# Attention score path of the second layer moved from two-bank PSUM pairs to single-bank tiles, with score and weight passes issued in bursts of four and the filler schedule re-cut to match

A Trainium2 kernel in Tile, reviewed for correctness before it was run.

## The reference

~~~python
import numpy as np
import jax
import jax.numpy as jnp
def _softmax(x, axis=-1):
    return jax.nn.softmax(x, axis=axis)
def _gelu(x):
    return jax.nn.gelu(x, approximate=True)
def _silu(x):
    return jax.nn.silu(x)
def _sigmoid(x):
    return jax.nn.sigmoid(x)
def _layernorm(x, axis=-1, eps=1e-05):
    m = jnp.mean(x, axis=axis, keepdims=True)
    v = jnp.var(x, axis=axis, keepdims=True)
    return (x - m) / jnp.sqrt(v + eps)
def _scatter_add(tgt, idx, src, axis=0):
    return tgt.at[idx].add(src)
def _segment_sum(src, seg, n):
    return jax.ops.segment_sum(src, seg, n)
kernel_name = 'mk_prb_d2_jaxref_r8_9c1601'
def setup_inputs(seed: int=0):
    np.random.seed(seed)
    _w = jnp.asarray
    def _L0_attn_setup():
        import jax, jax.numpy as jnp
        import numpy as np
        HID = 256
        HEADS = 16
        HD = HID // HEADS
        EPS = 1e-06
        def _heads(x, b, s):
            return x.reshape(b, s, HEADS, HD).transpose(0, 2, 1, 3)
        key = jax.random.key(seed)
        ks = jax.random.split(key, 9)
        s = 1.0 / np.sqrt(HID)
        return {'hidden_states': jax.random.normal(ks[0], (4, 512, HID), jnp.float32), 'q_w': jax.random.normal(ks[1], (HID, HID), jnp.float32) * s, 'q_b': jnp.zeros((HID,), jnp.float32), 'k_w': jax.random.normal(ks[2], (HID, HID), jnp.float32) * s, 'k_b': jnp.zeros((HID,), jnp.float32), 'v_w': jax.random.normal(ks[3], (HID, HID), jnp.float32) * s, 'v_b': jnp.zeros((HID,), jnp.float32), 'o_w': jax.random.normal(ks[4], (HID, HID), jnp.float32) * s, 'o_b': jnp.zeros((HID,), jnp.float32)}
    _L0_attn_in = _L0_attn_setup()
    def _L0_ffn_setup():
        import jax, jax.numpy as jnp
        import numpy as np
        D_MODEL = 256
        D_EXPERT = 1024
        EPS = 1e-08
        def ternary_quant(w):
            scale = jnp.mean(jnp.abs(w)) + EPS
            q = jnp.clip(jnp.round(w / scale), -1.0, 1.0) * scale
            return w + jax.lax.stop_gradient(q - w)
        key = jax.random.key(seed)
        k_x, k_up, k_gate, k_down = jax.random.split(key, 4)
        std_in = 1.0 / np.sqrt(D_MODEL)
        std_exp = 1.0 / np.sqrt(D_EXPERT)
        return {'x': jax.random.normal(k_x, (4, 256, D_MODEL), dtype=jnp.float32), 'W_up': jax.random.normal(k_up, (D_EXPERT, D_MODEL), dtype=jnp.float32) * std_in, 'W_gate': jax.random.normal(k_gate, (D_EXPERT, D_MODEL), dtype=jnp.float32) * std_in, 'W_down': jax.random.normal(k_down, (D_MODEL, D_EXPERT), dtype=jnp.float32) * std_exp}
    _L0_ffn_in = _L0_ffn_setup()
    def _L1_attn_setup():
        import jax, jax.numpy as jnp
        import numpy as np
        EMBED_DIM = 256
        NUM_HEADS = 16
        HEAD_DIM = EMBED_DIM // NUM_HEADS
        BASE = 10000.0
        def rotate_half(x):
            half = x.shape[-1] // 2
            x1, x2 = (x[..., :half], x[..., half:])
            return jnp.concatenate([-x2, x1], axis=-1)
        def apply_rope(x, base=BASE):
            S, Dh = (x.shape[-2], x.shape[-1])
            inv_freq = 1.0 / base ** (jnp.arange(0, Dh, 2, dtype=jnp.float32) / Dh)
            t = jnp.arange(S, dtype=jnp.float32)
            freqs = jnp.einsum('i,j->ij', t, inv_freq)
            emb = jnp.concatenate([freqs, freqs], axis=-1)
            return x * jnp.cos(emb) + rotate_half(x) * jnp.sin(emb)
        key = jax.random.key(seed)
        ks = jax.random.split(key, 9)
        B, S, D = (2, 256, EMBED_DIM)
        xavier = lambda k, shape: jax.random.uniform(k, shape, jnp.float32, -1.0, 1.0) * float(np.sqrt(6.0 / (shape[0] + shape[1])))
        return {'x': jax.random.normal(ks[0], (B, S, D), jnp.float32), 'q_w': xavier(ks[1], (D, D)), 'k_w': xavier(ks[2], (D, D)), 'v_w': xavier(ks[3], (D, D)), 'q_b': jnp.zeros((D,), jnp.float32), 'k_b': jnp.zeros((D,), jnp.float32), 'v_b': jnp.zeros((D,), jnp.float32), 'out_w': xavier(ks[4], (D, D)), 'out_b': jnp.zeros((D,), jnp.float32)}
    _L1_attn_in = _L1_attn_setup()
    def _L1_ffn_setup():
        import jax, jax.numpy as jnp
        import numpy as np
        HIDDEN = 256
        INTER = 1024
        SCALE = 64.0
        def fwht(x):
            orig_shape = x.shape
            n = orig_shape[-1]
            x = x.reshape(-1, n)
            h = 1
            while h < n:
                x = x.reshape(-1, n // (2 * h), 2, h)
                a, b = (x[:, :, 0, :], x[:, :, 1, :])
                x = jnp.stack([a + b, a - b], axis=2).reshape(-1, n)
                h *= 2
            return (x / jnp.sqrt(jnp.asarray(n, x.dtype))).reshape(orig_shape)
        key = jax.random.key(seed)
        ks = jax.random.split(key, 8)
        inp = jax.random.normal(ks[0], (4, 256, HIDDEN), dtype=jnp.float32)
        SU_ug = jnp.where(jax.random.bernoulli(ks[1], 0.5, (HIDDEN,)), 1.0, -1.0).astype(jnp.float32)
        SU_dp = jnp.where(jax.random.bernoulli(ks[2], 0.5, (INTER,)), 1.0, -1.0).astype(jnp.float32)
        Wscale_ug = jax.random.uniform(ks[3], (2 * INTER,), jnp.float32, 0.5, 1.5)
        Wscale_dp = jax.random.uniform(ks[4], (HIDDEN,), jnp.float32, 0.5, 1.5)
        W_up = jax.random.normal(ks[5], (INTER, HIDDEN), dtype=jnp.float32) * 0.02
        W_gate = jax.random.normal(ks[6], (INTER, HIDDEN), dtype=jnp.float32) * 0.02
        W_down = jax.random.normal(ks[7], (HIDDEN, INTER), dtype=jnp.float32) * 0.02
        return {'input': inp, 'SU_ug': SU_ug, 'SU_dp': SU_dp, 'Wscale_ug': Wscale_ug, 'Wscale_dp': Wscale_dp, 'W_up': W_up, 'W_gate': W_gate, 'W_down': W_down}
    _L1_ffn_in = _L1_ffn_setup()
    _d = {'L0_attn_hidden_states': _L0_attn_in['hidden_states'], 'L0_attn_q_w': _L0_attn_in['q_w'], 'L0_attn_q_b': _L0_attn_in['q_b'], 'L0_attn_k_w': _L0_attn_in['k_w'], 'L0_attn_k_b': _L0_attn_in['k_b'], 'L0_attn_v_w': _L0_attn_in['v_w'], 'L0_attn_v_b': _L0_attn_in['v_b'], 'L0_attn_o_w': _L0_attn_in['o_w'], 'L0_attn_o_b': _L0_attn_in['o_b'], 'L0_ffn_W_up': _L0_ffn_in['W_up'], 'L0_ffn_W_gate': _L0_ffn_in['W_gate'], 'L0_ffn_W_down': _L0_ffn_in['W_down'], 'L1_attn_q_w': _L1_attn_in['q_w'], 'L1_attn_k_w': _L1_attn_in['k_w'], 'L1_attn_v_w': _L1_attn_in['v_w'], 'L1_attn_q_b': _L1_attn_in['q_b'], 'L1_attn_k_b': _L1_attn_in['k_b'], 'L1_attn_v_b': _L1_attn_in['v_b'], 'L1_attn_out_w': _L1_attn_in['out_w'], 'L1_attn_out_b': _L1_attn_in['out_b'], 'L1_ffn_SU_ug': _L1_ffn_in['SU_ug'], 'L1_ffn_SU_dp': _L1_ffn_in['SU_dp'], 'L1_ffn_Wscale_ug': _L1_ffn_in['Wscale_ug'], 'L1_ffn_Wscale_dp': _L1_ffn_in['Wscale_dp'], 'L1_ffn_W_up': _L1_ffn_in['W_up'], 'L1_ffn_W_gate': _L1_ffn_in['W_gate'], 'L1_ffn_W_down': _L1_ffn_in['W_down']}
    _x0 = _d['L0_attn_hidden_states']
    _d['L0_attn_hidden_states'] = jax.random.normal(jax.random.fold_in(jax.random.key(seed), 1), (2, 1024, 256), dtype=_x0.dtype)
    del _x0
    return _d
def reference(L0_attn_hidden_states, L0_attn_q_w, L0_attn_q_b, L0_attn_k_w, L0_attn_k_b, L0_attn_v_w, L0_attn_v_b, L0_attn_o_w, L0_attn_o_b, L0_ffn_W_up, L0_ffn_W_gate, L0_ffn_W_down, L1_attn_q_w, L1_attn_k_w, L1_attn_v_w, L1_attn_q_b, L1_attn_k_b, L1_attn_v_b, L1_attn_out_w, L1_attn_out_b, L1_ffn_SU_ug, L1_ffn_SU_dp, L1_ffn_Wscale_ug, L1_ffn_Wscale_dp, L1_ffn_W_up, L1_ffn_W_gate, L1_ffn_W_down):
    def _L0_attn_ref(hidden_states, q_w, q_b, k_w, k_b, v_w, v_b, o_w, o_b):
        import jax, jax.numpy as jnp
        import numpy as np
        HID = 256
        HEADS = 16
        HD = HID // HEADS
        EPS = 1e-06
        def _heads(x, b, s):
            return x.reshape(b, s, HEADS, HD).transpose(0, 2, 1, 3)
        b, s, _ = hidden_states.shape
        q = _heads(hidden_states @ q_w.T + q_b, b, s)
        k = _heads(hidden_states @ k_w.T + k_b, b, s)
        v = _heads(hidden_states @ v_w.T + v_b, b, s)
        qp = jax.nn.elu(q) + 1.0
        kp = jax.nn.elu(k) + 1.0
        kv = jnp.einsum('bhsd,bhse->bhde', kp, v)
        z = jnp.einsum('bhsd,bhd->bhs', qp, kp.sum(axis=2))[..., None]
        attn = jnp.einsum('bhsd,bhde->bhse', qp, kv) / (z + EPS)
        out = attn.transpose(0, 2, 1, 3).reshape(b, s, HID)
        return out @ o_w.T + o_b
    def _L0_ffn_ref(x, W_up, W_gate, W_down):
        import jax, jax.numpy as jnp
        import numpy as np
        D_MODEL = 256
        D_EXPERT = 1024
        EPS = 1e-08
        def ternary_quant(w):
            scale = jnp.mean(jnp.abs(w)) + EPS
            q = jnp.clip(jnp.round(w / scale), -1.0, 1.0) * scale
            return w + jax.lax.stop_gradient(q - w)
        wu = ternary_quant(W_up)
        wg = ternary_quant(W_gate)
        wd = ternary_quant(W_down)
        up = jnp.einsum('bsd,ed->bse', x, wu)
        gate = jnp.einsum('bsd,ed->bse', x, wg)
        hidden = jax.nn.silu(up) * gate
        return jnp.einsum('bse,de->bsd', hidden, wd)
    def _L1_attn_ref(x, q_w, k_w, v_w, q_b, k_b, v_b, out_w, out_b):
        import jax, jax.numpy as jnp
        import numpy as np
        EMBED_DIM = 256
        NUM_HEADS = 16
        HEAD_DIM = EMBED_DIM // NUM_HEADS
        BASE = 10000.0
        def rotate_half(x):
            half = x.shape[-1] // 2
            x1, x2 = (x[..., :half], x[..., half:])
            return jnp.concatenate([-x2, x1], axis=-1)
        def apply_rope(x, base=BASE):
            S, Dh = (x.shape[-2], x.shape[-1])
            inv_freq = 1.0 / base ** (jnp.arange(0, Dh, 2, dtype=jnp.float32) / Dh)
            t = jnp.arange(S, dtype=jnp.float32)
            freqs = jnp.einsum('i,j->ij', t, inv_freq)
            emb = jnp.concatenate([freqs, freqs], axis=-1)
            return x * jnp.cos(emb) + rotate_half(x) * jnp.sin(emb)
        B, S, D = x.shape
        H, Dh = (NUM_HEADS, HEAD_DIM)
        scaling = Dh ** (-0.5)
        q = (x @ q_w.T + q_b).reshape(B, S, H, Dh).transpose(0, 2, 1, 3)
        k = (x @ k_w.T + k_b).reshape(B, S, H, Dh).transpose(0, 2, 1, 3)
        v = (x @ v_w.T + v_b).reshape(B, S, H, Dh).transpose(0, 2, 1, 3)
        q = apply_rope(q)
        k = apply_rope(k)
        attn = jnp.einsum('bhqd,bhkd->bhqk', q, k) * scaling
        probs = jax.nn.softmax(attn, axis=-1)
        out = jnp.einsum('bhqk,bhkd->bhqd', probs, v)
        out = out.transpose(0, 2, 1, 3).reshape(B, S, D)
        return out @ out_w.T + out_b
    def _L1_ffn_ref(input, SU_ug, SU_dp, Wscale_ug, Wscale_dp, W_up, W_gate, W_down):
        import jax, jax.numpy as jnp
        import numpy as np
        HIDDEN = 256
        INTER = 1024
        SCALE = 64.0
        def fwht(x):
            orig_shape = x.shape
            n = orig_shape[-1]
            x = x.reshape(-1, n)
            h = 1
            while h < n:
                x = x.reshape(-1, n // (2 * h), 2, h)
                a, b = (x[:, :, 0, :], x[:, :, 1, :])
                x = jnp.stack([a + b, a - b], axis=2).reshape(-1, n)
                h *= 2
            return (x / jnp.sqrt(jnp.asarray(n, x.dtype))).reshape(orig_shape)
        n = SU_ug.shape[0]
        x = input.reshape(-1, n)
        x = fwht(x * SU_ug) / SCALE
        x_up = x @ W_up.T * (Wscale_ug[:INTER] * SCALE)
        x_gate = x @ W_gate.T * (Wscale_ug[INTER:] * SCALE)
        x = jax.nn.silu(x_gate) * x_up
        x = fwht(x * SU_dp) / SCALE
        x = x @ W_down.T * (Wscale_dp * SCALE)
        return x.reshape(input.shape)
    x = L0_attn_hidden_states
    xn = _layernorm(x, axis=-1)
    x = x + _L0_attn_ref(xn, L0_attn_q_w, L0_attn_q_b, L0_attn_k_w, L0_attn_k_b, L0_attn_v_w, L0_attn_v_b, L0_attn_o_w, L0_attn_o_b) + _L0_ffn_ref(xn, L0_ffn_W_up, L0_ffn_W_gate, L0_ffn_W_down)
    xn = _layernorm(x, axis=-1)
    x = x + _L1_attn_ref(xn, L1_attn_q_w, L1_attn_k_w, L1_attn_v_w, L1_attn_q_b, L1_attn_k_b, L1_attn_v_b, L1_attn_out_w, L1_attn_out_b) + _L1_ffn_ref(xn, L1_ffn_SU_ug, L1_ffn_SU_dp, L1_ffn_Wscale_ug, L1_ffn_Wscale_dp, L1_ffn_W_up, L1_ffn_W_gate, L1_ffn_W_down)
    return x
_drawn_inputs = setup_inputs
def setup_inputs(seed=0):
    import zlib
    import numpy as np
    out = dict(_drawn_inputs(seed))
    spreads = {'L0_attn_q_b': (0.0, 2.0),
     'L0_attn_k_b': (0.0, 2.0),
     'L0_attn_v_b': (0.0, 0.1),
     'L0_attn_o_b': (0.0, 0.1),
     'L1_attn_q_b': (0.0, 2.0),
     'L1_attn_k_b': (0.0, 2.0),
     'L1_attn_v_b': (0.0, 0.378),
     'L1_attn_out_b': (0.0, 0.405)}
    factors = {'L0_attn_q_w': 7.63,
     'L0_attn_k_w': 3.182,
     'L1_ffn_Wscale_ug': 4.163,
     'L1_ffn_Wscale_dp': 5.791}
    for name, (base, spread) in spreads.items():
        noise = np.random.default_rng([zlib.crc32(name.encode()), seed]).standard_normal(out[name].shape)
        drawn = base * np.exp(spread * noise) if base else spread * noise
        out[name] = jnp.asarray(drawn.astype(out[name].dtype))
    for name, factor in factors.items():
        out[name] = (out[name] * factor).astype(out[name].dtype)
    return out
~~~

## The kernel before

This version passed the check below.

~~~python
from contextlib import ExitStack
import numpy as np
import concourse.bacc as bacc
import concourse.bass as bass
import concourse.tile as tile
from concourse import mybir
from concourse._compat import with_exitstack
from concourse.bass_utils import run_bass_kernel_spmd
from concourse.masks import make_identity
F32 = mybir.dt.float32
AF = mybir.ActivationFunctionType
ALU = mybir.AluOpType
AX = mybir.AxisListType
PSUM = bass.MemoryType.PSUM
PE = mybir.EngineType.PE
P = 128
B, S, D = 2, 1024, 256
NH, HD = 16, 16
E = 1024
NB = E // P
C = 512
NC = B * S // C
CT = C // P
BT = S // P
F = 256
HS = 32
VW = HD + 1
NG = 4
LN_EPS = 1e-5
Z_EPS = 1e-6
T_EPS = 1e-8
COL = 4 / 2400
TR = 2 / 2400
@with_exitstack
def tile_two_layers(ctx: ExitStack, tc: tile.TileContext, a: dict, out: bass.AP):
    nc = tc.nc
    x_d = a["x"].rearrange("(t p) d -> p t d", p=P)
    out_d = out.rearrange("(t p) d -> p t d", p=P)
    const = ctx.enter_context(tc.tile_pool(name="const", bufs=1))
    small = ctx.enter_context(tc.tile_pool(name="small", bufs=4))
    ps = ctx.enter_context(tc.tile_pool(name="ps", bufs=1, space=PSUM))
    def pair(name):
        return ps.tile([P, 2, C], F32, tag="pair", name=name, bufs=2)
    def bank(name):
        return ps.tile([P, C], F32, tag="bank", name=name, bufs=3)
    po = ps.tile([P, C], F32, tag="po", name="po")
    nc.vector.memset(po, 0.0)
    def load(pool, name, view, shape, tag=None):
        t = pool.tile(list(shape), F32, tag=tag or name, name=name)
        nc.sync.dma_start(out=t, in_=view)
        return t
    def load_w(pool, name, k, n, tag=None):
        return load(pool, name, a[name].rearrange("(k p) n -> p k n", p=P), [P, k // P, n], tag)
    def load_row(pool, name, n):
        return load(pool, name, a[name].partition_broadcast(P), [P, n])
    xc = []
    for c in range(NC):
        t = const.tile([P, CT, D], F32, tag=f"x{c}", name=f"x{c}")
        nc.sync.dma_start(out=t, in_=x_d[:, c * CT : (c + 1) * CT, :])
        xc.append(t)
    xnT = [const.tile([P, 2, C], F32, tag=f"xnT{c}", name=f"xnT{c}") for c in range(NC)]
    ident = const.tile([P, P], F32, tag="ident", name="ident")
    make_identity(nc, ident)
    eps = const.tile([P, 1], F32, tag="eps", name="eps")
    nc.vector.memset(eps, LN_EPS)
    ones = const.tile([P, P], F32, tag="ones", name="ones")
    nc.vector.memset(ones, 1.0)
    def mm(out_, pairs):
        for i, (lhsT, rhs) in enumerate(pairs):
            nc.tensor.matmul(out_, lhsT=lhsT, rhs=rhs, start=(i == 0), stop=(i == len(pairs) - 1))
    def norm_T(pool, src, dst):
        stats = small.tile([P, CT, 6], F32, tag="stats", name="stats")
        mv = small.tile([P, CT, 2], F32, tag="mv", name="mv")
        for j in range(CT):
            nc.vector.bn_stats(stats[:, j, :], src[:, j, :])
            nc.vector.bn_aggr(mv[:, j, :], stats[:, j, :])
        rstd = small.tile([P, CT], F32, tag="rstd", name="rstd")
        nc.scalar.activation(rstd, mv[:, :, 1], AF.Sqrt, bias=eps)
        nc.vector.reciprocal(rstd, rstd)
        xn = pool.tile([P, CT, D], F32, tag="stage", name="xn")
        for j in range(CT):
            nc.vector.tensor_scalar(
                xn[:, j, :], src[:, j, :], mv[:, j, 0:1], rstd[:, j : j + 1], ALU.subtract, ALU.mult
            )
        for k in range(2):
            pt = bank("pt")
            for j in range(CT):
                nc.tensor.transpose(pt[:, j * P : (j + 1) * P], xn[:, j, k * P : (k + 1) * P], ident)
            nc.vector.tensor_copy(dst[:, k, :], pt)
            yield CT * P * TR
    def ffn(cc, first, second, half_scale, scale, down):
        c, at = divmod(cc * F, C)
        hid = []
        for e in range(NB):
            cols = slice(e * P, (e + 1) * P)
            pug = bank("pug").rearrange("p (w n) -> p w n", w=2)
            for w, weight in enumerate((first, second)):
                for k in range(2):
                    nc.tensor.matmul(
                        pug[:, w, :],
                        lhsT=weight[:, k, cols],
                        rhs=xnT[c][:, k, at : at + F],
                        start=(k == 0),
                        stop=(k == 1),
                    )
                    if (w, k) != (1, 1):
                        yield F * COL
            act = const.tile([P, F], F32, tag="act", name="act", bufs=3)
            nc.scalar.activation(act, pug[:, 0, :], AF.Tanh, scale=half_scale(e))
            nc.vector.scalar_tensor_tensor(act, act, 1.0, pug[:, 0, :], ALU.add, ALU.mult)
            h = const.tile([P, F], F32, tag="hid", name="hid", bufs=12)
            nc.vector.scalar_tensor_tensor(h, pug[:, 1, :], scale(e), act, ALU.mult, ALU.mult)
            hid.append(h)
            yield F * COL
        for j in range(F // P):
            t = at // P + j
            cols = slice(j * P, (j + 1) * P)
            py = bank("py")[:, 0:D]
            for e in range(NB):
                nc.tensor.matmul(py, lhsT=hid[e][:, cols], rhs=down[:, e, :], start=(e == 0), stop=(e == NB - 1))
                if e < NB - 1:
                    yield D * COL
            nc.vector.tensor_add(xc[c][:, t, :], py, xc[c][:, t, :])
            yield D * COL
    def run(gen):
        for _ in gen:
            pass
    wqkv = load_w(const, "wqkvT1", D, 3 * D)
    qkvb = load_row(const, "qkvb1", 3 * D)
    wo1 = load_w(const, "woT1", D, D)
    ob1 = load_row(const, "ob1", D)
    trig = load(const, "trig", a["trig"], [P, BT, 2, HD // 2])
    l0 = ExitStack()
    w0 = l0.enter_context(tc.tile_pool(name="w0", bufs=1))
    sb = l0.enter_context(tc.tile_pool(name="sa", bufs=2))
    wq = load_w(w0, "wqT0", D, D)
    wkv = load_w(w0, "wkvT0", D, 2 * D)
    qb = load(w0, "qb0", a["qb0"], [P, 2])
    kvb = load_row(w0, "kvb0", 2 * D)
    mask = load(w0, "mask", a["mask"], [P, P + 8])
    wo = load_w(w0, "woT0", D, D)
    ob = load_row(w0, "ob0", D)
    tern = {
        n: load_w(const, n, k, m, tag=t)
        for n, k, m, t in (("wuT0", D, E, "wA"), ("wgT0", D, E, "wB"), ("wdT0", E, D, "wC"))
    }
    ws_ug = load(const, "ws_ug", a["ws_ug"], [P, 2 * NB])
    su_half = const.tile([P, 1], F32, tag="su_half", name="su_half")
    sgd = const.tile([P, 1], F32, tag="sgd", name="sgd")
    for c in range(NC):
        run(norm_T(sb, xc[c], xnT[c]))
    for b in range(B):
        qT0 = []
        kp = sb.tile([P, BT, D], F32, tag="kp", name="kp", bufs=1)
        va0 = sb.tile([P, BT, 2, P + 8], F32, tag="va0", name="va0")
        nc.gpsimd.memset(va0[:, :, :, P:], 1.0)
        chunks = range(b * NC // B, (b + 1) * NC // B)
        for c in chunks:
            q = sb.tile([P, 2, C], F32, tag="q", name="q", bufs=3)
            pq = pair("pq")
            for m in range(2):
                mm(pq[:, m, :], [(wq[:, k, m * P : (m + 1) * P], xnT[c][:, k, :]) for k in range(2)])
                r = sb.tile([P, C], F32, tag="r", name="r")
                nc.scalar.activation(r, pq[:, m, :], AF.Relu, bias=qb[:, m : m + 1])
                t = sb.tile([P, C], F32, tag="t", name="t")
                nc.vector.tensor_scalar(t, pq[:, m, :], qb[:, m : m + 1], 0.0, ALU.add, ALU.min)
                nc.scalar.activation(t, t, AF.Exp)
                nc.gpsimd.tensor_tensor(q[:, m, :], r, t, ALU.add)
            qT0.append(q)
            kc = sb.tile([P, CT, D], F32, tag="kc", name="kc")
            i0 = c * CT - b * BT
            for j in range(0, CT, 2):
                pkv = pair("pkv")
                for i in range(2):
                    cols = slice((j + i) * P, (j + i + 1) * P)
                    mm(pkv[:, i, :], [(xnT[c][:, k, cols], wkv[:, k, :]) for k in range(2)])
                    nc.vector.tensor_add(kc[:, j + i, :], pkv[:, i, 0:D], kvb[:, 0:D])
                    nc.vector.tensor_add(
                        va0[:, i0 + j + i, :, 0:P],
                        pkv[:, i, D:].rearrange("p (g d) -> p g d", g=2),
                        kvb[:, D:].rearrange("p (g d) -> p g d", g=2),
                    )
            t = sb.tile([P, CT, D], F32, tag="kt", name="kt", bufs=1)
            nc.vector.tensor_scalar_min(t, kc, 0.0)
            nc.scalar.activation(t, t, AF.Exp)
            nc.vector.scalar_tensor_tensor(kp[:, i0 : i0 + CT, :], kc, 0.0, t, ALU.max, ALU.add)
        kv = sb.tile([P, 2, P + 8], F32, tag="kv", name="kv")
        for g in range(2):
            pk = bank("pk")
            mm(pk[:, 0 : P + 8], [(kp[:, i, g * P : (g + 1) * P], va0[:, i, g, :]) for i in range(BT)])
            nc.vector.tensor_mul(kv[:, g, :], pk[:, 0 : P + 8], mask)
        for ci, c in enumerate(chunks):
            att = sb.tile([P, CT, D], F32, tag="att0", name="att0")
            for j in range(CT):
                pa = bank("pa")
                pav = pa[:, 0 : 2 * (P + 8)].rearrange("p (g n) -> p g n", g=2)
                for g in range(2):
                    mm(pav[:, g, :], [(qT0[ci][:, g, j * P : (j + 1) * P], kv[:, g, :])])
                rz = small.tile([P, 2, 8], F32, tag="rz", name="rz")
                nc.vector.tensor_scalar_add(rz, pav[:, :, P:], Z_EPS)
                nc.vector.reciprocal(rz, rz)
                nc.vector.tensor_mul(
                    att[:, j, :].rearrange("p (g h d) -> p g h d", g=2, h=8),
                    pav[:, :, 0:P].rearrange("p g (h d) -> p g h d", h=8),
                    rz.unsqueeze(3).to_broadcast([P, 2, 8, HD]),
                )
            attT = sb.tile([P, 2, C], F32, tag="attT", name="attT", bufs=1)
            pt = pair("pt0")
            for k in range(2):
                for j in range(CT):
                    nc.tensor.transpose(pt[:, k, j * P : (j + 1) * P], att[:, j, k * P : (k + 1) * P], ident)
                nc.scalar.copy(attT[:, k, :], pt[:, k, :])
            nc.gpsimd.tensor_tensor(xc[c], xc[c], ob.unsqueeze(1).to_broadcast([P, CT, D]), ALU.add)
            for j in range(CT):
                py = bank("py")[:, 0:D]
                mm(py, [(attT[:, k, j * P : (j + 1) * P], wo[:, k, :]) for k in range(2)])
                nc.vector.tensor_add(xc[c][:, j, :], py, xc[c][:, j, :])
    scales = {}
    for name, w in tern.items():
        part = small.tile([P, 1], F32, tag="part", name="part")
        nc.vector.tensor_reduce(part, w, AX.XY, ALU.add, apply_absolute_value=True)
        pt = bank("pt")
        mm(pt[:, 0:1], [(ones, part)])
        sc = w0.tile([P, 3], F32, tag=f"sc_{name}", name=f"sc_{name}")
        nc.vector.tensor_scalar(sc[:, 0:1], pt[:, 0:1], 1.0 / (D * E), T_EPS, ALU.mult, ALU.add)
        nc.vector.tensor_scalar_mul(sc[:, 1:2], sc[:, 0:1], 0.5)
        nc.vector.tensor_scalar_mul(sc[:, 2:3], sc[:, 0:1], -0.5)
        wv = w.rearrange("p k n -> p (k n)")
        above = sb.tile([P, D * E // P], F32, tag="above", name="above", bufs=1)
        nc.vector.tensor_scalar(above, wv, sc[:, 1:2], None, ALU.is_gt)
        nc.vector.scalar_tensor_tensor(wv, wv, sc[:, 2:3], above, ALU.is_lt, ALU.subtract)
        scales[name] = sc
    nc.vector.tensor_copy(su_half, scales["wuT0"][:, 2:3])
    nc.vector.tensor_mul(sgd, scales["wgT0"][:, 0:1], scales["wdT0"][:, 0:1])
    nc.vector.tensor_mul(sgd, sgd, su_half)
    l0.close()
    def ffn0(cc):
        return ffn(
            cc,
            tern["wuT0"],
            tern["wgT0"],
            lambda e: su_half,
            lambda e: sgd,
            tern["wdT0"],
        )
    def norm1(c):
        yield from norm_T(at, xc[c], xnT[c])
        nc.gpsimd.tensor_tensor(xc[c], xc[c], ob1.unsqueeze(1).to_broadcast([P, CT, D]), ALU.add)
    at = ctx.enter_context(tc.tile_pool(name="at", bufs=2))
    pads = []
    for i in range(2):
        t = at.tile([P, 2 * NH, HS], F32, tag=f"pad{i}", name=f"pad{i}", bufs=1)
        nc.vector.memset(t, 0.0)
        nc.vector.memset(t[:, NH:, HD : HD + 1], 1.0)
        pads.append(t)
    tops = []
    for n in range(2):
        t = at.tile([P, CT, 4, HS], F32, tag=f"top{n}", name=f"top{n}", bufs=1)
        nc.gpsimd.memset(t, 0.0)
        tops.append(t)
    qT, kT, va = {}, {}, {}
    def heads_of(b):
        made = []
        for gg in range(2):
            tiles = [
                at.tile([P, 2, S], F32, tag="qT", name="qT", bufs=3),
                at.tile([P, 2, S], F32, tag="kT", name="kT", bufs=3),
                at.tile([P, BT, 8, VW], F32, tag="va", name="va", bufs=3),
            ]
            nc.gpsimd.memset(tiles[2][:, :, :, HD:], 1.0)
            for i in range(2):
                g = 2 * gg + i
                qT[b, g], kT[b, g] = tiles[0][:, i, :], tiles[1][:, i, :]
                va[b, g] = tiles[2][:, :, 4 * i : 4 * i + 4, :]
            made.append(tiles)
        def lay_out(i, pad):
            for s in range(2):
                pt = bank("pt").rearrange("p (g n) -> p g n", g=NG)
                for g in range(NG):
                    heads = pad[:, s * NH + 4 * g : s * NH + 4 * g + 4, :].rearrange("p h d -> p (h d)")
                    nc.tensor.transpose(pt[:, g, :], heads, ident)
                for gg in range(2):
                    nc.scalar.copy(made[gg][s][:, :, i * P : (i + 1) * P], pt[:, 2 * gg : 2 * gg + 2, :])
                yield NG * P * TR
        last = None
        for i in range(BT):
            c, j = divmod(b * BT + i, CT)
            xt = [xnT[c][:, k, j * P : (j + 1) * P] for k in range(2)]
            pqk = bank("pqk")
            for k in range(2):
                nc.tensor.matmul(pqk, lhsT=xt[k], rhs=wqkv[:, k, 0 : 2 * D], start=(k == 0), stop=(k == 1))
                yield 2 * D * COL
            pv = bank("pv")[:, 0:D]
            mm(pv, [(xt[k], wqkv[:, k, 2 * D :]) for k in range(2)])
            for gg in range(2):
                nc.vector.tensor_add(
                    made[gg][2][:, i, :, 0:HD],
                    pv[:, gg * P : (gg + 1) * P].rearrange("p (h d) -> p h d", d=HD),
                    qkvb[:, 2 * D + gg * P : 2 * D + (gg + 1) * P].rearrange("p (h d) -> p h d", d=HD),
                )
            qk = at.tile([P, 2 * NH, 2, HD // 2], F32, tag="qk", name="qk")
            nc.vector.tensor_add(qk.rearrange("p h t f -> p (h t f)"), pqk, qkvb[:, 0 : 2 * D])
            cos, sin = (
                trig[:, i, s, :].unsqueeze(1).unsqueeze(1).to_broadcast([P, 2 * NH, 2, HD // 2]) for s in range(2)
            )
            qs = at.tile([P, 2 * NH, 2, HD // 2], F32, tag="qs", name="qs", bufs=1)
            nc.gpsimd.tensor_tensor(qs, qk, sin, ALU.mult)
            nc.vector.tensor_tensor(qk, qk, cos, ALU.mult)
            pad = pads[i % 2]
            half = HD // 2
            nc.vector.tensor_tensor(pad[:, :, 0:half], qk[:, :, 0, :], qs[:, :, 1, :], ALU.subtract)
            nc.gpsimd.tensor_tensor(pad[:, :, half:HD], qk[:, :, 1, :], qs[:, :, 0, :], ALU.add)
            yield 2 * D * COL
            if last is not None:
                yield from lay_out(*last)
            last = (i, pad)
        yield from lay_out(*last)
    hm = load(const, "hadamard", a["hadamard"], [P, P])
    hneg = const.tile([P, P], F32, tag="hneg", name="hneg")
    nc.vector.tensor_scalar_mul(hneg, hm, -1.0)
    su_ug = load(const, "su_ug", a["su_ug"], [P, 2])
    su_dp = load(const, "su_dp", a["su_dp"], [P, NB])
    ws_dp = load_row(const, "ws_dp", D)
    nc.vector.tensor_scalar_mul(ws_ug[:, 0:NB], ws_ug[:, 0:NB], 1.0 / 16.0)
    nc.vector.tensor_scalar_mul(ws_ug[:, NB:], ws_ug[:, NB:], 0.5 / 16.0)
    nc.vector.tensor_mul(ws_ug[:, 0:NB], ws_ug[:, 0:NB], ws_ug[:, NB:])
    nc.vector.tensor_scalar_mul(su_dp, su_dp, 1.0 / 32.0)
    had = {}
    def hadamard_in(name, tag):
        eff = const.tile([P, 2, E], F32, tag=tag, name=f"eff_{name}")
        view = a[name].rearrange("(k p) n -> p k n", p=P)
        for n in range(E // C):
            cols = slice(n * C, (n + 1) * C)
            raw = at.tile([P, 2, C], F32, tag="stage", name="raw")
            nc.sync.dma_start(out=raw, in_=view[:, :, cols])
            for m in range(2):
                pw = bank("pw")
                for k, h in enumerate((hm, hneg if m else hm)):
                    nc.tensor.matmul(pw, lhsT=h, rhs=raw[:, k, :], start=(k == 0), stop=(k == 1))
                    if k == 0:
                        yield C * COL
                nc.vector.tensor_scalar_mul(eff[:, m, cols], pw, su_ug[:, m : m + 1])
                yield C * COL
        had[name] = eff
    def hadamard_down():
        wd1 = const.tile([P, NB, D], F32, tag="wC", name="wd1")
        view = a["wdT1"].rearrange("(k p) n -> p k n", p=P)
        for n in range(NB // 2):
            raw = at.tile([P, 2, D], F32, tag="stage", name="raw")
            nc.sync.dma_start(out=raw, in_=view[:, 2 * n : 2 * n + 2, :])
            pw = bank("pw")
            mm(pw, [(hm, raw.rearrange("p k n -> p (k n)"))])
            nc.vector.tensor_copy(wd1[:, 2 * n : 2 * n + 2, :].rearrange("p k n -> p (k n)"), pw)
            yield C * COL
        other = const.tile([P, NB, D], F32, tag="wB", name="had_wd")
        src, dst = wd1, other
        for h in (1, 2, 4):
            s4 = src.rearrange("p (a two b) n -> p a two (b n)", two=2, b=h)
            d4 = dst.rearrange("p (a two b) n -> p a two (b n)", two=2, b=h)
            nc.gpsimd.tensor_tensor(d4[:, :, 0, :], s4[:, :, 0, :], s4[:, :, 1, :], ALU.add)
            nc.gpsimd.tensor_tensor(d4[:, :, 1, :], s4[:, :, 0, :], s4[:, :, 1, :], ALU.subtract)
            src, dst = dst, src
        for e in range(NB):
            nc.vector.scalar_tensor_tensor(wd1[:, e, :], src[:, e, :], su_dp[:, e : e + 1], ws_dp, ALU.mult, ALU.mult)
        had["wdT1"] = wd1
    def hadamards():
        yield from hadamard_down()
        yield from hadamard_in("wgT1", "wA")
        yield from hadamard_in("wuT1", "wB")
    parts_left = [C // F + 1] * NC
    def part_done(c):
        parts_left[c] -= 1
        if parts_left[c] == 0:
            nc.sync.dma_start(out=out_d[:, c * CT : (c + 1) * CT, :], in_=xc[c])
    def ffn1(cc):
        yield from ffn(
            cc,
            had["wgT1"],
            had["wuT1"],
            lambda e: ws_ug[:, NB + e : NB + e + 1],
            lambda e: ws_ug[:, e : e + 1],
            had["wdT1"],
        )
        part_done(cc * F // C)
    units = [(b, g) for b in range(B) for g in range(NG)]
    rows = [slice(h * HS, h * HS + HD) for h in range(4)]
    rows1 = [slice(h * HS, h * HS + HD + 1) for h in range(4)]
    peaks = {}
    STEPS = 32
    due = []
    def later(steps, f):
        due.append([steps, f])
    def tick():
        for d in due:
            d[0] -= 1
        ready = [d for d in due if d[0] <= 0]
        due[:] = [d for d in due if d[0] > 0]
        for _, f in ready:
            f()
    def scores_mm(u, j, sc):
        b, g = units[u]
        qt, r = divmod(j, 4)
        kh, p = divmod(r, 2)
        for i in range(2):
            r = rows[2 * p + i]
            mm(
                sc[:, i, :],
                [(qT[b, g][r, qt * P : (qt + 1) * P], kT[b, g][r, kh * C : (kh + 1) * C])],
            )
    def scores_max(u, j, sc):
        qt, r = divmod(j, 4)
        kh, p = divmod(r, 2)
        n, t = divmod(qt, CT)
        if (u, n) not in peaks:
            peaks[u, n] = small.tile([P, CT, 2, 4], F32, tag="peak", name="peak")
        peak = peaks[u, n]
        nc.vector.tensor_reduce(peak[:, t, kh, 2 * p : 2 * p + 2], sc, AX.X, ALU.max, negate=True)
        if j % 16 == 15:
            nc.vector.tensor_tensor(tops[n][:, :, :, HD], peak[:, :, 0, :], peak[:, :, 1, :], ALU.min)
            later(2, lambda: put_peaks(u, n))
    def put_peaks(u, n):
        b, g = units[u]
        cols = slice(n * C, (n + 1) * C)
        pt = bank("pt")
        for t in range(CT):
            nc.tensor.transpose(pt[:, t * P : (t + 1) * P], tops[n][:, t, :, :].rearrange("p h d -> p (h d)"), ident)
        nc.vector.tensor_add(qT[b, g][:, cols], pt, qT[b, g][:, cols])
    def weights_mm(u, i, p, sc):
        b, g = units[u]
        n, r = divmod(i, 16)
        kt = r // 2
        for k in range(2):
            r = rows1[2 * p + k]
            mm(sc[:, k, :], [(kT[b, g][r, kt * P : (kt + 1) * P], qT[b, g][r, n * C : (n + 1) * C])])
    def weights_exp(sc):
        pr = at.tile([P, 2, C], F32, tag="pr", name="pr", bufs=4)
        nc.scalar.activation(pr, sc, AF.Exp, scale=HD**-0.5)
        return pr
    att = {}
    def weigh(u, n, kt, pr):
        b, g = units[u]
        for h in range(4):
            nc.tensor.matmul(
                po[h * HS : h * HS + VW, :],
                lhsT=va[b, g][:, kt, h, :],
                rhs=pr[h // 2][:, h % 2, :],
                start=(kt == 0),
                stop=(kt == BT - 1),
            )
        if kt == BT - 1:
            oT = at.tile([P, C], F32, tag="oT", name="oT")
            nc.vector.tensor_copy(oT, po)
            later(1, lambda: normalise(u, n, oT))
    def normalise(u, n, oT):
        b, g = units[u]
        pt = bank("pt")
        for j in range(CT):
            nc.tensor.transpose(pt[:, j * P : (j + 1) * P], oT[:, j * P : (j + 1) * P], ident)
        p4 = pt.rearrange("p (t h s) -> p t h s", t=CT, h=4)
        rz = small.tile([P, CT, 4], F32, tag="rz1", name="rz1")
        nc.vector.reciprocal(rz, p4[:, :, :, HD])
        if g == 0:
            att[b, n] = at.tile([P, CT, D], F32, tag="att", name="att")
        nc.vector.tensor_mul(
            att[b, n][:, :, g * 4 * HD : (g + 1) * 4 * HD].rearrange("p t (h d) -> p t h d", h=4),
            p4[:, :, :, 0:HD],
            rz.unsqueeze(3).to_broadcast([P, CT, 4, HD]),
        )
        if g == NG - 1:
            later(2, lambda: queue_next(project(b, n)))
    def project(b, n):
        c = b * (NC // B) + n
        aT = at.tile([P, 2, C], F32, tag="stage", name="aT")
        for k in range(2):
            pt = bank("pt")
            for j in range(CT):
                nc.tensor.transpose(pt[:, j * P : (j + 1) * P], att[b, n][:, j, k * P : (k + 1) * P], ident)
            nc.vector.tensor_copy(aT[:, k, :], pt)
            yield CT * P * TR
        for j in range(CT):
            py = bank("py")[:, 0:D]
            mm(py, [(aT[:, k, j * P : (j + 1) * P], wo1[:, k, :]) for k in range(2)])
            nc.vector.tensor_add(xc[c][:, j, :], py, xc[c][:, j, :])
            yield 2 * D * COL
        part_done(c)
    filler = []
    spent = [0.0]
    def queue_next(gen):
        filler.insert(1, gen) if filler else filler.append(gen)
    def fill(us):
        spent[0] -= us
        while spent[0] < 0 and filler:
            try:
                spent[0] += next(filler[0])
            except StopIteration:
                filler.pop(0)
        if not filler:
            spent[0] = max(spent[0], 0.0)
    def drain():
        while filler:
            fill(1e3)
    with tc.manual_schedule(engines={PE}):
        for cc in range(6):
            run(ffn0(cc))
            if cc % 2:
                run(norm1(cc // 2))
        run(heads_of(0))
        filler += [ffn0(6), ffn0(7), norm1(3), hadamards()]
        for j in range(0, STEPS, 2):
            scs = [pair("sc") for _ in range(2)]
            for i in range(2):
                scores_mm(0, j + i, scs[i])
            for i in range(2):
                scores_max(0, j + i, scs[i])
            tick()
            fill(50.0 / 16)
        drain()
        filler += [ffn1(cc) for cc in range(8)]
        total = 8 * 48 * F * COL
        heads_cost = BT * (6 * D * COL + 2 * NG * P * TR)
        left = len(units) * STEPS
        pending = []
        for u in range(len(units)):
            ahead = u + 1 if u + 1 < len(units) else None
            if u == 2:
                queue_next(heads_of(1))
                heads_next = filler[1]
            prs = []
            for i in range(STEPS):
                p = i % 2
                if ahead is not None:
                    scm = pair("scm")
                    scores_mm(ahead, i, scm)
                sce = pair("sce")
                weights_mm(u, i, 1 - p, sce)
                if ahead is not None:
                    scores_max(ahead, i, scm)
                prs.append(weights_exp(sce))
                while pending:
                    weigh(*pending.pop(0))
                if p:
                    pending.append((u, i // 16, (i % 16) // 2, prs[::-1]))
                    prs = []
                tick()
                if u == 2:
                    fill(heads_cost / STEPS)
                else:
                    fill(total / (left - STEPS))
            if u == 2:
                while heads_next in filler:
                    fill(1.0)
        while pending:
            weigh(*pending.pop(0))
        while due or filler:
            tick()
            drain()
def _constants():
    h = np.ones((1, 1), np.float32)
    while len(h) < P:
        h = np.block([[h, h], [h, -h]])
    head = np.arange(P) // HD
    mask = np.concatenate([head[:, None] == head[None, :], head[:, None] == np.arange(8)[None, :]], axis=1)
    inv = np.float32(1.0) / np.float32(10000.0) ** (np.arange(0, HD, 2, dtype=np.float32) / np.float32(HD))
    freq = np.arange(S, dtype=np.float32)[:, None] * inv[None, :]
    trig = np.stack([np.cos(freq), np.sin(freq)], axis=1).astype(np.float32)
    return {
        "hadamard": h.astype(np.float32),
        "mask": mask.astype(np.float32),
        "trig": trig.reshape(BT, P, 2, HD // 2).transpose(1, 0, 2, 3),
    }
def _layout(i):
    def cols(v):
        return v.reshape(-1, P).T
    return {
        "x": i["L0_attn_hidden_states"].reshape(B * S, D),
        "wqT0": i["L0_attn_q_w"].T,
        "wkvT0": np.concatenate([i["L0_attn_k_w"], i["L0_attn_v_w"]]).T,
        "qb0": cols(i["L0_attn_q_b"]),
        "kvb0": np.concatenate([i["L0_attn_k_b"], i["L0_attn_v_b"]]),
        "woT0": i["L0_attn_o_w"].T,
        "ob0": i["L0_attn_o_b"],
        "wuT0": i["L0_ffn_W_up"].T,
        "wgT0": i["L0_ffn_W_gate"].T,
        "wdT0": i["L0_ffn_W_down"].T,
        "wqkvT1": np.concatenate([i["L1_attn_q_w"], i["L1_attn_k_w"], i["L1_attn_v_w"]]).T,
        "qkvb1": np.concatenate([i["L1_attn_q_b"], i["L1_attn_k_b"], i["L1_attn_v_b"]]),
        "woT1": i["L1_attn_out_w"].T,
        "ob1": i["L1_attn_out_b"],
        "su_ug": cols(i["L1_ffn_SU_ug"]),
        "su_dp": cols(i["L1_ffn_SU_dp"]),
        "ws_ug": cols(i["L1_ffn_Wscale_ug"]),
        "ws_dp": i["L1_ffn_Wscale_dp"],
        "wuT1": i["L1_ffn_W_up"].T,
        "wgT1": i["L1_ffn_W_gate"].T,
        "wdT1": i["L1_ffn_W_down"].T,
    }
def kernel(**inputs):
    given = {k: np.asarray(v) for k, v in inputs.items()}
    arrays = {k: np.ascontiguousarray(v) for k, v in {**_layout(given), **_constants()}.items()}
    nc = bacc.Bacc("TRN2", target_bir_lowering=False, num_devices=1)
    aps, sent = {}, {}
    for name, v in arrays.items():
        sent[f"in_{name}"] = v
        aps[name] = nc.dram_tensor(f"in_{name}", v.shape, mybir.dt.from_np(v.dtype), kind="ExternalInput").ap()
    out = nc.dram_tensor("out", (B * S, D), F32, kind="ExternalOutput").ap()
    with tile.TileContext(nc) as tc:
        tile_two_layers(tc, aps, out)
    r = run_bass_kernel_spmd(nc, [sent], core_ids=[0])
    return r.results[0]["out"].reshape(B, S, D)
~~~

## The change

The four PSUM banks that served as two double-bank `pair` slots become four independent `score` slots, so that the max pass of the next unit and the exp pass of the current unit are both double-buffered. Each score tile now carries two heads with 256 columns each, and `burst` issues up to four tiles of matmuls before their consumers. The unit loop becomes 16 steps of four quads, and peaks, probability tiles, pending value matmuls and filler budgets are re-indexed accordingly. The first layer's uses of `pair` become one bank per half.

~~~diff
--- before.py
+++ after.py
@@ -38,10 +38,10 @@
     out_d = out.rearrange("(t p) d -> p t d", p=P)
     const = ctx.enter_context(tc.tile_pool(name="const", bufs=1))
     small = ctx.enter_context(tc.tile_pool(name="small", bufs=4))
     ps = ctx.enter_context(tc.tile_pool(name="ps", bufs=1, space=PSUM))
-    def pair(name):
-        return ps.tile([P, 2, C], F32, tag="pair", name=name, bufs=2)
+    def score_bank(name):
+        return ps.tile([P, C], F32, tag="score", name=name, bufs=4)
     def bank(name):
         return ps.tile([P, C], F32, tag="bank", name=name, bufs=3)
     po = ps.tile([P, C], F32, tag="po", name="po")
     nc.vector.memset(po, 0.0)
@@ -156,31 +156,29 @@
         nc.gpsimd.memset(va0[:, :, :, P:], 1.0)
         chunks = range(b * NC // B, (b + 1) * NC // B)
         for c in chunks:
             q = sb.tile([P, 2, C], F32, tag="q", name="q", bufs=3)
-            pq = pair("pq")
             for m in range(2):
-                mm(pq[:, m, :], [(wq[:, k, m * P : (m + 1) * P], xnT[c][:, k, :]) for k in range(2)])
+                pq = score_bank("pq")
+                mm(pq, [(wq[:, k, m * P : (m + 1) * P], xnT[c][:, k, :]) for k in range(2)])
                 r = sb.tile([P, C], F32, tag="r", name="r")
-                nc.scalar.activation(r, pq[:, m, :], AF.Relu, bias=qb[:, m : m + 1])
+                nc.scalar.activation(r, pq, AF.Relu, bias=qb[:, m : m + 1])
                 t = sb.tile([P, C], F32, tag="t", name="t")
-                nc.vector.tensor_scalar(t, pq[:, m, :], qb[:, m : m + 1], 0.0, ALU.add, ALU.min)
+                nc.vector.tensor_scalar(t, pq, qb[:, m : m + 1], 0.0, ALU.add, ALU.min)
                 nc.scalar.activation(t, t, AF.Exp)
                 nc.gpsimd.tensor_tensor(q[:, m, :], r, t, ALU.add)
             qT0.append(q)
             kc = sb.tile([P, CT, D], F32, tag="kc", name="kc")
             i0 = c * CT - b * BT
-            for j in range(0, CT, 2):
-                pkv = pair("pkv")
-                for i in range(2):
-                    cols = slice((j + i) * P, (j + i + 1) * P)
-                    mm(pkv[:, i, :], [(xnT[c][:, k, cols], wkv[:, k, :]) for k in range(2)])
-                    nc.vector.tensor_add(kc[:, j + i, :], pkv[:, i, 0:D], kvb[:, 0:D])
-                    nc.vector.tensor_add(
-                        va0[:, i0 + j + i, :, 0:P],
-                        pkv[:, i, D:].rearrange("p (g d) -> p g d", g=2),
-                        kvb[:, D:].rearrange("p (g d) -> p g d", g=2),
-                    )
+            for j in range(CT):
+                pkv = score_bank("pkv")
+                mm(pkv, [(xnT[c][:, k, j * P : (j + 1) * P], wkv[:, k, :]) for k in range(2)])
+                nc.vector.tensor_add(kc[:, j, :], pkv[:, 0:D], kvb[:, 0:D])
+                nc.vector.tensor_add(
+                    va0[:, i0 + j, :, 0:P],
+                    pkv[:, D:].rearrange("p (g d) -> p g d", g=2),
+                    kvb[:, D:].rearrange("p (g d) -> p g d", g=2),
+                )
             t = sb.tile([P, CT, D], F32, tag="kt", name="kt", bufs=1)
             nc.vector.tensor_scalar_min(t, kc, 0.0)
             nc.scalar.activation(t, t, AF.Exp)
             nc.vector.scalar_tensor_tensor(kp[:, i0 : i0 + CT, :], kc, 0.0, t, ALU.max, ALU.add)
@@ -204,13 +202,13 @@
                     pav[:, :, 0:P].rearrange("p g (h d) -> p g h d", h=8),
                     rz.unsqueeze(3).to_broadcast([P, 2, 8, HD]),
                 )
             attT = sb.tile([P, 2, C], F32, tag="attT", name="attT", bufs=1)
-            pt = pair("pt0")
             for k in range(2):
+                pt = score_bank("pt0")
                 for j in range(CT):
-                    nc.tensor.transpose(pt[:, k, j * P : (j + 1) * P], att[:, j, k * P : (k + 1) * P], ident)
-                nc.scalar.copy(attT[:, k, :], pt[:, k, :])
+                    nc.tensor.transpose(pt[:, j * P : (j + 1) * P], att[:, j, k * P : (k + 1) * P], ident)
+                nc.scalar.copy(attT[:, k, :], pt)
             nc.gpsimd.tensor_tensor(xc[c], xc[c], ob.unsqueeze(1).to_broadcast([P, CT, D]), ALU.add)
             for j in range(CT):
                 py = bank("py")[:, 0:D]
                 mm(py, [(attT[:, k, j * P : (j + 1) * P], wo[:, k, :]) for k in range(2)])
@@ -385,9 +383,11 @@
     units = [(b, g) for b in range(B) for g in range(NG)]
     rows = [slice(h * HS, h * HS + HD) for h in range(4)]
     rows1 = [slice(h * HS, h * HS + HD + 1) for h in range(4)]
     peaks = {}
-    STEPS = 32
+    pending = []
+    HALF = C // 2
+    QUADS = 64
     due = []
     def later(steps, f):
         due.append([steps, f])
     def tick():
@@ -396,47 +396,60 @@
         ready = [d for d in due if d[0] <= 0]
         due[:] = [d for d in due if d[0] > 0]
         for _, f in ready:
             f()
-    def scores_mm(u, j, sc):
+    def scores_mm(u, i, sc):
         b, g = units[u]
-        qt, r = divmod(j, 4)
-        kh, p = divmod(r, 2)
-        for i in range(2):
-            r = rows[2 * p + i]
+        qt, kq, p = i // 8, i % 8 // 2, i % 2
+        for k in range(2):
+            r = rows[2 * p + k]
             mm(
-                sc[:, i, :],
-                [(qT[b, g][r, qt * P : (qt + 1) * P], kT[b, g][r, kh * C : (kh + 1) * C])],
+                sc[:, k, :],
+                [(qT[b, g][r, qt * P : (qt + 1) * P], kT[b, g][r, kq * HALF : (kq + 1) * HALF])],
             )
-    def scores_max(u, j, sc):
-        qt, r = divmod(j, 4)
-        kh, p = divmod(r, 2)
+    def scores_max(u, i, sc):
+        qt, kq, p = i // 8, i % 8 // 2, i % 2
         n, t = divmod(qt, CT)
         if (u, n) not in peaks:
-            peaks[u, n] = small.tile([P, CT, 2, 4], F32, tag="peak", name="peak")
+            peaks[u, n] = small.tile([P, CT, 4, 4], F32, tag="peak", name="peak")
         peak = peaks[u, n]
-        nc.vector.tensor_reduce(peak[:, t, kh, 2 * p : 2 * p + 2], sc, AX.X, ALU.max, negate=True)
-        if j % 16 == 15:
+        nc.vector.tensor_reduce(peak[:, t, kq, 2 * p : 2 * p + 2], sc, AX.X, ALU.max, negate=True)
+        if i % 32 == 31:
+            nc.vector.tensor_tensor(peak[:, :, 0:2, :], peak[:, :, 0:2, :], peak[:, :, 2:4, :], ALU.min)
             nc.vector.tensor_tensor(tops[n][:, :, :, HD], peak[:, :, 0, :], peak[:, :, 1, :], ALU.min)
-            later(2, lambda: put_peaks(u, n))
+            later(1, lambda: put_peaks(u, n))
     def put_peaks(u, n):
         b, g = units[u]
         cols = slice(n * C, (n + 1) * C)
         pt = bank("pt")
         for t in range(CT):
             nc.tensor.transpose(pt[:, t * P : (t + 1) * P], tops[n][:, t, :, :].rearrange("p h d -> p (h d)"), ident)
         nc.vector.tensor_add(qT[b, g][:, cols], pt, qT[b, g][:, cols])
-    def weights_mm(u, i, p, sc):
+    def weights_mm(u, i, sc):
         b, g = units[u]
-        n, r = divmod(i, 16)
-        kt = r // 2
+        n, kt, half, p = i // 32, i % 32 // 4, i % 4 // 2, 1 - i % 2
+        at_q = n * C + half * HALF
         for k in range(2):
             r = rows1[2 * p + k]
-            mm(sc[:, k, :], [(kT[b, g][r, kt * P : (kt + 1) * P], qT[b, g][r, n * C : (n + 1) * C])])
-    def weights_exp(sc):
-        pr = at.tile([P, 2, C], F32, tag="pr", name="pr", bufs=4)
-        nc.scalar.activation(pr, sc, AF.Exp, scale=HD**-0.5)
-        return pr
+            mm(sc[:, k, :], [(kT[b, g][r, kt * P : (kt + 1) * P], qT[b, g][r, at_q : at_q + HALF])])
+    prs = {}
+    def weights_exp(u, i, sc):
+        half, p = i % 4 // 2, 1 - i % 2
+        key = (u, i // 4, p)
+        if key not in prs:
+            prs[key] = at.tile([P, 2, C], F32, tag="pr", name="pr", bufs=4)
+        nc.scalar.activation(prs[key][:, :, half * HALF : (half + 1) * HALF], sc, AF.Exp, scale=HD**-0.5)
+        if i % 4 == 3:
+            pending.append((u, i // 32, i % 32 // 4, [prs.pop((u, i // 4, q)) for q in range(2)]))
+    passes = {"m": (scores_mm, scores_max), "e": (weights_mm, weights_exp)}
+    def burst(items):
+        made = []
+        for kind, u, i in items:
+            sc = score_bank(f"sc{kind}").rearrange("p (k n) -> p k n", k=2)
+            passes[kind][0](u, i, sc)
+            made.append(sc)
+        for (kind, u, i), sc in zip(items, made):
+            passes[kind][1](u, i, sc)
     att = {}
     def weigh(u, n, kt, pr):
         b, g = units[u]
         for h in range(4):
@@ -505,48 +518,33 @@
             if cc % 2:
                 run(norm1(cc // 2))
         run(heads_of(0))
         filler += [ffn0(6), ffn0(7), norm1(3), hadamards()]
-        for j in range(0, STEPS, 2):
-            scs = [pair("sc") for _ in range(2)]
-            for i in range(2):
-                scores_mm(0, j + i, scs[i])
-            for i in range(2):
-                scores_max(0, j + i, scs[i])
+        for i in range(0, QUADS, 4):
+            burst([("m", 0, i + k) for k in range(4)])
             tick()
             fill(50.0 / 16)
         drain()
         filler += [ffn1(cc) for cc in range(8)]
         total = 8 * 48 * F * COL
         heads_cost = BT * (6 * D * COL + 2 * NG * P * TR)
-        left = len(units) * STEPS
-        pending = []
+        slots = (len(units) - 2) * QUADS // 4
         for u in range(len(units)):
             ahead = u + 1 if u + 1 < len(units) else None
             if u == 2:
                 queue_next(heads_of(1))
                 heads_next = filler[1]
-            prs = []
-            for i in range(STEPS):
-                p = i % 2
-                if ahead is not None:
-                    scm = pair("scm")
-                    scores_mm(ahead, i, scm)
-                sce = pair("sce")
-                weights_mm(u, i, 1 - p, sce)
-                if ahead is not None:
-                    scores_max(ahead, i, scm)
-                prs.append(weights_exp(sce))
-                while pending:
-                    weigh(*pending.pop(0))
-                if p:
-                    pending.append((u, i // 16, (i % 16) // 2, prs[::-1]))
-                    prs = []
+            for i in range(0, QUADS, 4):
+                for at_i in (i, i + 2):
+                    if ahead is not None:
+                        burst([(k, w, at_i + d) for d in range(2) for k, w in (("m", ahead), ("e", u))])
+                    elif at_i == i:
+                        burst([("e", u, i + d) for d in range(4)])
+                    if at_i == i:
+                        while pending[:-1] if ahead is None else pending:
+                            weigh(*pending.pop(0))
                 tick()
-                if u == 2:
-                    fill(heads_cost / STEPS)
-                else:
-                    fill(total / (left - STEPS))
+                fill(heads_cost / (QUADS // 4) if u == 2 else total / slots)
             if u == 2:
                 while heads_next in filler:
                     fill(1.0)
         while pending:
~~~

## The check

The check is the build for the chip, then a run in the instruction-level simulator with its race detector on. The run must end, and the outputs must be finite and agree with the reference within bounds. The ways it can end:

A. it passes
B. a data race: two accesses to the same memory (SBUF, PSUM or DRAM) that nothing orders, a PSUM bank conflict among them
C. a semaphore race: a wait that different increments can meet, or an increment or clear that is not ordered with a wait and can change what the wait sees
D. deadlock or hang: instructions wait on each other for ever, whether the build finds the cycle, the simulator stops, or the run times out
E. NaN or inf turns up in an output or on the way
F. wrong values: finite, but they differ from the reference by more than the check allows
G. a read of memory that was never written or still holds another tile's data, or an access out of bounds
H. the build refuses the kernel: no space, an operand or instruction that the hardware rules do not allow, or a check of the builder such as low-precision accumulation
I. the chip stops the program with an error

## The review, before the run

**PSUM budget.** Four `score` banks, three `bank` banks and one `po` bank make eight, as before. The first-layer users (`pq`, `pkv`, `pt0`) each fill one 512-column bank and read the same columns as before.

**Indices, scores.** For `i` in 0..63, `qt=i//8`, `kq=i%8//2` and `p=i%2` cover 8 query tiles, 4 key quarters and 2 head pairs once each. `peak` is `[P, CT, 4, 4]` and is full at `i%32==31`. Two `min` operations fold four negated maxima. Safe.

**Indices, weights.** `n=i//32`, `kt=i%32//4`, `half=i%4//2` and `p=1-i%2`. Both halves of both `pr` tiles are written before `i%4==3` pops them. The list order q=0,1 matches `pr[h//2]`. Safe.

**`pr` slots (4).** Step g opens two tiles in its first burst, then weighs group g-1, then finishes g. Group g-2 was weighed earlier in PE order. In the last unit, `pending[:-1]` leaves one group waiting, so the peak is again four tiles. No cycle.

**Peaks.** `later(1, ...)` fires in the tick of the same step, after the last reduce. Both `put_peaks` of a unit precede that unit's first weights. Safe, at worst a PE stall.

**`bank` slots (3).** Only `filler[0]` is ever paused, holding one bank. `put_peaks` fires on step indices 7 and 15, `normalise` on 8 and 0, so they no longer share a tick. Safe.

**`att` slots (2).** `project(0,0)` is queued at step index 10 of unit 3, behind an `ffn1` with about 3 us left. Fourteen fills of 1.71 us precede unit 4's first `normalise`. Safe.

**Second `heads_of`.** Unit 1's last `weigh` is emitted in step 0 of unit 2, before the fill, so the slot reuse of `qT`, `kT` and `va` is free.

**SBUF.** The totals come to about 88.8 kB const, 2.3 kB small and 117.5 kB `at`. That is roughly 208.6 kB of 213.0 kB usable. `peak` adds 512 bytes. Fits.

**Written bits.** Each half of a score tile is a single start-and-stop matmul. The second clears bits but not data, and nothing accumulates afterwards. Safe.

**Two row tiles in one bank.** This is the place that deserves the least trust. `burst` makes `score_bank(...).rearrange("p (k n) -> p k n", k=2)`, so `sc[:, 0, :]` and `sc[:, 1, :]` are columns 0–255 and 256–511 of the same 2 KiB bank.

`scores_mm` fills them from `rows[2 * p]` and `rows[2 * p + 1]`, which are 16 rows at partitions 0 and 32, or 64 and 96. `weights_mm` does the same with 17 rows. Each pair sits in two different 32-row groups of the array. Both outputs cover all 128 partitions, hence all four quadrants.

The Trainium skill's TensorE page says matmuls in different row groups run concurrently, starting about 4 ns apart. The Trainium skill's PSUM page says different row tiles may not access the same bank at the same time, that software must synchronise them, and that disjoint columns are no protection.

At N=256 the overlap is almost the whole matmul. Neither `mm` nor `burst` puts a wait between the pair; program order on PE is the only order. It occurs in every `m` and `e` item: 64 items × 8 units × 2 kinds.

The old code avoided this. `[P, 2, C]` put each head in its own bank, and the `p` / `1 - p` pairing sent four row groups to four banks. The `po` matmuls are safe because they use full rows and different output quadrants.

What remains open is whether Tile inserts a PE-to-PE wait for same-bank row tiles, or whether the race detector treats PE as strictly serial. Nothing in the code closes this.

**Numerics.** The subtracted maximum and the exp scale are unchanged.

Chances: A 0.40, B 0.48, C 0.01, D 0.04, E 0.01, F 0.02, G 0.01, H 0.02, I 0.01.

Forecast: B

## The result

The version failed with a data race.

~~~text
PsumBankConflict: PSUM bank conflict (core 0): PE WRITE(scm_1707) and the earlier PE WRITE(scm_1707) both use PSUM bank 4, partitions 0-31, and nothing orders them: the earlier instruction is PE instruction #620 and engine PE is only synchronized with PE instructions through #607. PSUM collision: two Tensor Engine matmuls from different row tiles (stationary operands at SBUF partitions 0 and 32, tiling mode 32x128) write the same PSUM bank quadrant (partitions 0-127 and 0-127) without ordering. The PE array runs different row tiles of one tiling mode concurrently; on trn2 this is NRT error 1004 (PSUM_COLLISION) at 4 or more fp32 columns per matmul and silently wrong sums at 1-2 columns. Order the two with a semaphore wait, or put them on different banks. (neuron-cc's scheduler fences such pairs, in a pass concourse does not run; Tile serializes the accesses to each PSUM bank.)
Prior Instruction I-1708 :  PE Matmult out=[dt.float32@scm_1707_set:[[512, 128], [1, 256]]] in=[dt.float32@kT_1468_set:[[2048, 16], [1, 256]], dt.float32@qT_1467_set:[[2048, 16], [1, 128]]] start_tensor_calc=True stop_tensor_calc=True tile_size=(32, 128) tile_position=(0, 0) 
Current Instruction I-1709 :  PE Matmult out=[dt.float32@scm_1707_set+256:[[512, 128], [1, 256]]] in=[dt.float32@kT_1468_set+65536:[[2048, 16], [1, 256]], dt.float32@qT_1467_set+65536:[[2048, 16], [1, 128]]] start_tensor_calc=True stop_tensor_calc=True tile_size=(32, 128) tile_position=(32, 0)  update:S[PE_49]+=2
~~~

## Why

The fault is a layout in which one PSUM bank takes two matmuls from two different row tiles of the PE array, with nothing ordering them.

Three lines make it:
- `score_bank` allocates `[P, C]`, which is one bank of 512 fp32 columns.
- `burst` views it as `score_bank(f"sc{kind}").rearrange("p (k n) -> p k n", k=2)`. `sc[:, 0, :]` is columns 0–255 and `sc[:, 1, :]` columns 256–511 of that bank.
- `scores_mm` loops `for k in range(2)` with `r = rows[2 * p + k]`. The two halves therefore come from stationary rows that start 32 partitions apart. `weights_mm` does the same with `rows1[2 * p + k]`.

The message matches this number for number. The outputs are `scm_1707_set` and `scm_1707_set+256`, each with 128 partitions and 256 columns. The operands of the second matmul sit at `+65536`. With a row pitch of 2048 that is exactly 32 partitions and zero columns. The tile positions are `(0, 0)` and `(32, 0)`, both with `tile_size=(32, 128)`.

Zero column offset in `kT` gives `kq=0`, and in `qT` gives `qt=0`. Start partitions 0 and 32 give `p=0`. So this is item `i=0` of a unit whose `g` is even. The first such item in code order is unit 0 in the opening `burst([("m", 0, i + k) for k in range(4)])`.

The earlier matmul is PE instruction #620, and PE is synchronised with its own stream only through #607. No wait stands between the pair. Program order on PE does not serve as one, because the array runs different row tiles concurrently. Both outputs span partitions 0–127, so they share all four quadrants. Disjoint columns do not help.

The version before the change used the same row pairs but wrote them to `[P, 2, C]` tiles. Each head then had its own 512-column bank.

No repair is shown. One that keeps four single-bank tiles is to let an item be one head by 512 columns instead of two heads by 256 (not run):
- In `scores_mm`, the 64 items of a unit become 8 query tiles × 2 key halves × 4 heads, with one matmul into `sc`.
- In `weights_mm`, they become 2 query chunks × 8 key tiles × 4 heads.
- The `k=2` view in `burst`, `peak`, the `tensor_reduce` target, the `min` folding and the `pr` slice in `weights_exp` must change to match.

Each score tile then has one row tile of the array writing it. The next tile in that slot must wait for the reader of the previous one. This removes the shared bank rather than hiding it. Going back to two-bank tiles removes it too. A semaphore wait between the two matmuls, which the message also offers, would order them but give up their overlap (not run).

The `pq`, `pkv` and `pt0` changes have nothing to do with the fault, since those matmuls use all 128 rows. Neither do the new `later(1, ...)`, the `pending[:-1]` rule or the filler budgets.

Two things are not settled. The message ends with "Tile serializes the accesses to each PSUM bank", yet no such wait was in force here. Whether `tc.manual_schedule(engines={PE})` or the treatment of two accesses on one engine explains that is not shown. The run also stopped at this pair, so the weight pass and what depends on it were built but not simulated.

## On a chip

It would do harm on trn2. The Trainium skill's PSUM page reports, as measured, that two TensorE writes from different row tiles of one tiling mode into one bank and quadrant raise error 1004 at four or more fp32 columns per matmul, and these matmuls have 256; the tool message says the same. Which elements would come out wrong is not shown.

## The review in hindsight

The review named the cause and the letter. The deciding step combined two facts: the halves of `sc` are "columns 0–255 and 256–511 of the same 2 KiB bank", and the rows that fill them sit "in two different 32-row groups of the array". It then set aside the two usual excuses, disjoint columns and program order on PE, and saw that the old `[P, 2, C]` tiles had kept the heads in separate banks.

It left A at 0.40 because it could not tell whether Tile adds a PE-to-PE wait or whether the checker treats PE as serial. That was a fair gap, since neither the code nor the PSUM page answers it. The message does: the pair was checked as concurrent, and PE was synchronised only through #607. The run began, so the build had found no slot cycle and no lack of SBUF space. The review's verdicts on what the attention loop computes are not confirmed by this run, which ended at the conflict.

## What to carry to other kernels

When PSUM tiles are narrowed from two banks to one, list for each bank which row groups of the array write it, taken from the start partitions of the stationary operands. Two row tiles of one tiling mode in one bank and quadrant must be ordered, for example by a semaphore wait or an explicit drain, or kept apart, for example in separate banks; disjoint columns and PE program order are not enough. Where 32-row heads are the contracted rows and their outputs share quadrants, prefer one head over more columns in a bank to several heads over fewer, and check what orders the next head that uses that bank.
